# Gated sequence mixer followed by a top-2 mixture-of-experts feed-forward

A Trainium2 kernel in raw Bass, and a series of changes to it. Each change is traced through the code, then its result is given.

The kernel loads 8192 tokens into `xacc` in four quarters, normalizes them on VectorE, and transposes them on TensorE, through PSUM, into `xnT`. A mixer then works on 16 groups of 512 tokens in steps spread over TensorE, ScalarE and VectorE, while router logits from `xnT` give each token two experts and two slots. GpSimd scatters the normalized rows into `xs_dram`. The expert loop takes 512-row tiles and splits weights and activations into a rounded part and a remainder (`whi`, `wlo`, `xhi`, `xlo`) before three matmuls are summed in PSUM. Results go to `ys_dram`, are gathered with addition into `xacc` and are stored; explicit semaphores order all of it.

## The inputs

The reference program's inputs, by name, type and shape:

~~~text
L0_attn_x: float32 [32, 256, 128]
L0_attn_W_in: float32 [512, 128]
L0_attn_conv_w: float32 [256, 1, 4]
L0_attn_conv_b: float32 [256]
L0_attn_W_x: float32 [288, 256]
L0_attn_W_dt: float32 [256, 256]
L0_attn_b_dt: float32 [256]
L0_attn_A_log: float32 [256, 16]
L0_attn_D: float32 [256]
L0_attn_W_out: float32 [128, 256]
L0_ffn_w_gate: float32 [128, 8]
L0_ffn_w1: float32 [8, 128, 256]
L0_ffn_w3: float32 [8, 128, 256]
L0_ffn_w2: float32 [8, 256, 128]
~~~

## The kernel

This version passes the check below. Parts that the changes do not touch are left out, as marked.

~~~python
import concourse.bass as bass
from concourse import mybir
from contextlib import ExitStack
F32 = mybir.dt.float32
F32R = mybir.dt.float32r
I32 = mybir.dt.int32
U32 = mybir.dt.uint32
ALU = mybir.AluOpType
ACT = mybir.ActivationFunctionType
AX_X = mybir.AxisListType.X
P = 128
BATCH, SEQ, D = 32, 256, 128
TOKENS = BATCH * SEQ
TILES = TOKENS // P
GROUP = 512
GROUPS = TOKENS // GROUP
GT = GROUP // P
SPG = GROUP // SEQ
INNER, STATE, TAPS = 256, 16, 4
HALVES = INNER // P
EXPERTS, HID, TOP_K = 8, 256, 2
SLOTS = 512
PAIRS = TOKENS * TOP_K
MOE_TILES = (PAIRS + EXPERTS * (SLOTS - 1)) // SLOTS
EPS = 1e-5
QUARTERS = 4
FILLED = 16 * 2 * GT
QT = TILES // QUARTERS
ROW = D + EXPERTS
STEPS_A = 7
EXP_CAP = 40.0
SLOT3 = 3
REGION = TOKENS + SLOTS
CHUNKS = ((0, 1), (1, 2), (3, 1))
SETUP_AT = (5, 7, 9)
GATHERS = (0, 1, 2, 6, 7, 3, 4, 5)
EARLY = (6, 7)
STORES = (0, 1, 2, 3, 4, 6, 5, 7)
CHAIN = 7
def block_kernel(nc, x, W_in, conv_w, conv_b, W_x, W_dt, b_dt, A_log, D_skip, W_out,
                 w_gate, w1, w3, w2, out):
    xs_dram = nc.dram_tensor("moe_in", (EXPERTS * REGION, ROW), F32, kind="Internal").ap()
    ys_dram = nc.dram_tensor("moe_out", (MOE_TILES * SLOTS, D), F32, kind="Internal").ap()
    ctx = ExitStack()
    with ctx:
        def sb(name, shape, dt=F32):
            return ctx.enter_context(nc.sbuf_tensor(name, shape, dt))
        def pb(name):
            return ctx.enter_context(nc.psum_tensor(name, [P, 2 * GROUP], F32))
        def sem(name):
            return ctx.enter_context(nc.semaphore(name))
        xacc = sb("xacc", [P, TILES, D])
        xnT = sb("xnT", [P, TOKENS])
        xn = sb("xn", [P, TILES * ROW])
# ... lines 55 to 87 left out
        thg = sb("thg", [P, SLOT3, 2, GROUP])
        whi = sb("whi", [P, 2, 2 * HID], F32R)
        wlo = sb("wlo", [P, 2, 2 * HID], F32R)
        xhi = sb("xhi", [P, 2, SLOTS], F32R)
        xlo = sb("xlo", [P, 2, SLOTS], F32R)
        def in_xn(at, n):
            return xn[:, at:at + n]
        w13 = [in_xn(512 * b, 512) for b in range(2)]
        w2b = [in_xn(1024 + 256 * b, 256) for b in range(2)]
# ... lines 97 to 100 left out
        def flat(t):
            return t.rearrange("p a b -> p (a b)")
# ... lines 103 to 121 left out
        row_f = flat(al[:, :, :])[:, 960:960 + MOE_TILES]
        skip = flat(al[:, :, :])[:, 1000:1008]
        pad_f = flat(al[:, :, :])[:, 1008:1016]
        move = flat(al[:, :, :])[:, 1016:1024]
        st = flat(gbuf[:, :, :])[:, 0:QT * 6].rearrange("p (j s) -> p j s", s=6)
        mv = flat(gbuf[:, :, :])[:, 128:128 + QT * 2].rearrange("p (j s) -> p j s", s=2)
        var = flat(gbuf[:, :, :])[:, 192:192 + QT]
        std = flat(gbuf[:, :, :])[:, 224:224 + QT]
        rst = flat(gbuf[:, :, :])[:, 256:256 + QT]
        nrt = flat(gbuf[:, :, :])[:, 288:288 + QT]
        def je(t):
            return t.rearrange("p (j e) -> p j e", e=EXPERTS)
        L = je(hbuf[:, 0, :])
        L2 = je(hbuf[:, 1, :])
        oh1 = je(ybuf[:, 0, :])
        oh2 = je(ybuf[:, 1, :])
        msk = je(y2[:, 0, :])
        tmp = je(y2[:, 1, :])
        tot = je(sz[:, 2, 0, :])
        inc = je(sz[:, 2, 1, :])
        m1 = gbuf[:, 1, 0:64]
        m2 = gbuf[:, 1, 64:128]
        c1 = gbuf[:, 1, 128:192]
        sf = gbuf[:, 1, 192:320].rearrange("p (k j) -> p k j", k=TOP_K)
        dlt = gbuf[:, 1, 320:384]
        den = gbuf[:, 1, 384:448]
        prob = flat(xc[:, 2, :, :])[:, 936:936 + 64]
        cmp_m = flat(xc[:, 2, :, :])[:, 0:EXPERTS * 16].rearrange("p (e m) -> p e m", e=EXPERTS)
        cmp_t = flat(xc[:, 2, :, :])[:, 128:128 + MOE_TILES * EXPERTS].rearrange("p (t e) -> p t e", e=EXPERTS)
        cmp_s = flat(xc[:, 2, :, :])[:, 512:512 + MOE_TILES * EXPERTS].rearrange("p (t e) -> p t e", e=EXPERTS)
        tail = flat(xc[:, 2, :, :])[:, 896:896 + MOE_TILES]
        PA, PB, PC, PD = pb("PA"), pb("PB"), pb("PC"), pb("PD")
        s_x = [sem(f"s_x_{q}") for q in range(QUARTERS)]
        s_wg = sem("s_wg")
        s_wld = sem("s_wld")
        s_zrow = sem("s_zrow")
        s_fill = sem("s_fill")
        s_cst = sem("s_cst")
        s_wtp = sem("s_wtp")
        s_wcp = sem("s_wcp")
        s_dve = sem("s_dve")
        s_var = sem("s_var")
        s_std = sem("s_std")
        s_xn = sem("s_xn")
        s_xt = sem("s_xt")
        s_xnT = sem("s_xnT")
        s_lg = sem("s_lg")
        s_lcp = sem("s_lcp")
        s_msk = sem("s_msk")
        s_rk = sem("s_rk")
        s_dlt = sem("s_dlt")
        s_edl = sem("s_edl")
        s_slot = sem("s_slot")
        s_eid = sem("s_eid")
        s_back = sem("s_back")
        s_scat = sem("s_scat")
        s_xp = sem("s_xp")
        s_z = sem("s_z")
        s_tap0 = sem("s_tap0")
        s_taps = sem("s_taps")
        s_cv = sem("s_cv")
        s_xc = sem("s_xc")
        s_sz = sem("s_sz")
        s_u = sem("s_u")
        s_g = sem("s_g")
        s_abs = sem("s_abs")
        s_exp = sem("s_exp")
# ... lines 189 to 204 left out
        s_xhi = sem("s_xhi")
        s_xlo = sem("s_xlo")
        s_h1 = sem("s_h1")
        s_h3 = sem("s_h3")
        s_sil = sem("s_sil")
        s_hid = sem("s_hid")
        s_y = sem("s_y")
        s_yc = sem("s_yc")
        s_pe = sem("s_pe")
        s_ps = sem("s_ps")
        s_got = [sem(f"s_got_{k}") for k in range(GROUPS // 2)]
        s_store = sem("s_store")
        x_q = x.rearrange("b l d -> (b l) d").rearrange("(q j p) d -> q p j d", q=QUARTERS, p=P)
        out_t = out.rearrange("b l d -> (b l) d").rearrange("(j p) d -> p j d", p=P)
        ys_tile = ys_dram.rearrange("(t j p) d -> p t j d", p=P, j=GT)
        ctx.enter_context(nc.allow_non_contiguous_dma(reason="three vectors of 256 elements"))
        block = ctx.enter_context(nc.Block())
        def mixer(eng, step, first, last):
            def whole(g):
                step(g, g % SLOT3, g + 1 < GROUPS, 0 <= g < GROUPS, 1 <= g <= GROUPS, g >= 2)
            start = max(first, 2)
            for g in range(first, min(start, last)):
                whole(g)
            turns = max(min(last, GROUPS - 1) - start, 0) // SLOT3
            if turns:
                with eng.Fori(0, turns) as i:
                    for k in range(SLOT3):
                        step(i * SLOT3 + (start + k), (start + k) % SLOT3, True, True, True, True)
            for g in range(start + turns * SLOT3, last):
                whole(g)
        @block.sync
        def _(sp):
            for q in range(QUARTERS):
                sp.dma_start(xacc[:, q * QT:(q + 1) * QT, :], x_q[q]).then_inc(s_x[q], 16)
                if q == 0:
                    sp.dma_start(wg[:, :], w_gate).then_inc(s_wg, 16)
            sp.dma_start(win_raw, W_in.rearrange("(a p) h -> p a h", p=P)).then_inc(s_wld, 16)
            sp.dma_start(wdt_raw, W_dt.rearrange("(a p) k -> p a k", p=P)).then_inc(s_wld, 16)
            sp.dma_start(wx_raw, W_x[2 * STATE:, :].rearrange("(a p) i -> p a i", p=P)).then_inc(s_wld, 16)
            sp.dma_start(wxB, W_x[0:STATE, :]).then_inc(s_wld, 16)
            sp.dma_start(wxC, W_x[STATE:2 * STATE, :]).then_inc(s_wld, 16)
            sp.dma_start(wo_raw, W_out).then_inc(s_wld, 16)
            sp.dma_start(cw[:, :, :], conv_w.rearrange("(c p) o k -> p c (o k)", p=P)).then_inc(s_wld, 16)
            sp.dma_start(cb[:, :], conv_b.rearrange("(c p) -> p c", p=P)).then_inc(s_wld, 16)
            sp.dma_start(bdt[:, :], b_dt.rearrange("(c p) -> p c", p=P)).then_inc(s_wld, 16)
            sp.dma_start(dsk[:, :], D_skip.rearrange("(c p) -> p c", p=P)).then_inc(s_wld, 16)
            def entry(table, t, last):
                at = slice(t, t + 1) if isinstance(t, int) else bass.ds(t, 1)
                return sp.value_load(table[0:1, at], min_val=0, max_val=last)
            def load_up(t, b, first):
                e = entry(eid_i, t, EXPERTS - 1)
                row = entry(src_i, t, EXPERTS * REGION - SLOTS)
                if not first:
                    sp.wait_ge(s_whi, t - 1)
                    sp.wait_ge(s_wlo, t - 1)
                dst = w13[b].rearrange("p (a h) -> p a h", a=2)
                sp.dma_start(dst[:, 0, :], w1[bass.ds(e, 1)].rearrange("e d h -> d (e h)")).then_inc(s_w13[b], 16)
                sp.dma_start(dst[:, 1, :], w3[bass.ds(e, 1)].rearrange("e d h -> d (e h)")).then_inc(s_w13[b], 16)
                if not first:
                    sp.wait_ge(s_T, t - 1)
                    sp.wait_ge(s_pe, t - 1)
                sp.dma_start(xs[b],
                             xs_dram[bass.ds(row, SLOTS), :].rearrange("(j p) d -> p j d", p=P)).then_inc(s_xs[b], 16)
            def load_down(t, b, first):
                e = entry(eid_i, t, EXPERTS - 1)
                if not first:
                    sp.wait_ge(s_y, t - 1)
                sp.dma_start(w2b[b].rearrange("p (o k d) -> p o k d", o=1, k=HALVES),
                             w2[bass.ds(e, 1)].rearrange("e (k p) d -> p e k d", p=P)).then_inc(s_w2[b], 16)
            def store(t, b):
                sp.wait_ge(s_yc, t + 1)
                dst = ys_tile[:, t:t + 1] if isinstance(t, int) else ys_tile[:, bass.ds(t, 1)]
                sp.dma_start(dst, yo[b].rearrange("p (o j d) -> p o j d", o=1, j=GT)).then_inc(s_ys[b], 16)
            sp.wait_ge(s_eid, 1)
            sp.wait_ge(s_zrow, 1)
            for e in range(EXPERTS):
                row = entry(pad_i, e, EXPERTS * REGION - SLOTS)
                sp.dma_start(xs_dram[bass.ds(row, SLOTS), :].rearrange("(j p) d -> p j d", p=P),
                             zrow[:, :, :].broadcast_to([P, GT, ROW])).then_inc(s_fill, 16)
            sp.wait_ge(s_fill, 16 * EXPERTS)
            sp.wait_ge(s_scat, 16 * TOP_K * TILES)
            load_up(0, 0, True)
            load_down(0, 0, True)
            load_up(1, 1, True)
            load_down(1, 1, True)
            load_up(2, 0, False)
            load_up(3, 1, False)
# ... lines 292 to 307 left out
            for k in STORES:
                sp.wait_ge(s_add, 2 * k + 3)
                sp.wait_ge(s_got[k], FILLED * TOP_K)
                at = slice(2 * k * GT, (2 * k + 2) * GT)
                sp.dma_start(out_t[:, at], xacc[:, at]).then_inc(s_store, 16)
            sp.wait_ge(s_store, 16 * (GROUPS // 2))
        @block.gpsimd
        def _(gp):
            gp.memset(ident[:, :], 0.0).then_inc(s_cst, 1)
            gp.memset(tri, 0.0).then_inc(s_cst, 1)
            gp.memset(ones_pp, 1.0).then_inc(s_cst, 1)
            gp.memset(inv16, 1.0 / STATE).then_inc(s_cst, 1)
            gp.memset(ones64, 1.0).then_inc(s_cst, 1)
            gp.iota(iot[:, 0:128], [[0, EXPERTS], [SLOTS, 16]], base=0, channel_multiplier=0).then_inc(s_cst, 1)
            gp.iota(iot[:, 128:128 + EXPERTS], [[-1, EXPERTS]], base=EXPERTS, channel_multiplier=0).then_inc(s_cst, 1)
            gp.iota(iot[:, 256:256 + MOE_TILES], [[1, MOE_TILES]], base=0, channel_multiplier=0).then_inc(s_cst, 1)
            gp.iota(iot[:, 320:320 + EXPERTS], [[REGION, EXPERTS]], base=0, channel_multiplier=0).then_inc(s_cst, 1)
            gp.wait_ge(s_cst, 9)
            gp.affine_select(out=ident[:, :], in_=ident[:, :], compare_op=ALU.not_equal, fill=1.0,
                             base=0, pattern=[[-1, P]], channel_multiplier=1).then_inc(s_cst, 1)
            gp.affine_select(out=tri, in_=tri, compare_op=ALU.is_ge, fill=1.0,
                             base=0, pattern=[[-1, P]], channel_multiplier=1).then_inc(s_cst, 1)
            for n, (q0, qn) in enumerate(CHUNKS):
                gp.wait_ge(s_slot, n + 1)
                for j in range(q0 * QT, (q0 + qn) * QT):
                    for k in range(TOP_K):
                        gp.indirect_dma_start(xs_dram, bass.IndirectOffsetOnAxis(ap=slot_u[:, k, j:j + 1], axis=0),
                                              xn_row[:, j, :], None).then_inc(s_scat, 16)
            def step(t, n, b, more):
                gp.wait_ge(s_whi, t + 1)
                if not (isinstance(t, int) and t < 2):
                    gp.wait_ge(s_h3, t - 1)
                gp.tensor_tensor(wlo[:, b, :], w13[b], whi[:, b, :].bitcast(F32), ALU.subtract).then_inc(s_wlo, 1)
            step(0, 0, 0, True)
            step(1, 0, 1, True)
            with gp.Fori(0, (MOE_TILES - 3) // 2) as i:
                step(i * 2 + 2, i + 1, 0, True)
                step(i * 2 + 3, i + 1, 1, True)
            step(MOE_TILES - 1, 0, 0, False)
            gp.wait_ge(s_ys[0], 16 * ((MOE_TILES + 1) // 2))
            gp.wait_ge(s_ys[1], 16 * (MOE_TILES // 2))
            def gather(k, c):
                if c:
                    gp.wait_ge(s_got[k], FILLED)
                elif k not in EARLY:
                    gp.wait_ge(s_add, 2 * k + 3)
                for tile in range(2 * k * GT, 2 * (k + 1) * GT):
                    gp.indirect_dma_start(
                        xacc[:, tile, :], None, ys_dram,
                        bass.IndirectOffsetOnAxis(ap=back_u[:, c, tile:tile + 1], axis=0),
                        compute_op=ALU.add).then_inc(s_got[k], 16)
            for n, k in enumerate(GATHERS):
                gather(k, 0)
                if n:
                    gather(GATHERS[n - 1], 1)
            gather(GATHERS[-1], 1)
        @block.tensor
        def _(pe):
            def setup(r):
                if r == 0:
# ... lines 368 to 370 left out
                    for kb in range(2):
                        for ob in range(2):
                            at = 512 + kb * 256 + ob * 128
                            last = pe.transpose(PB[:, at:at + P], wdt_raw[:, ob, kb * P:(kb + 1) * P], ident[:, :])
                elif r == 1:
                    pe.wait_ge(s_wcp, 2)
                    for ib in range(2):
                        pe.transpose(PB[:, ib * P:(ib + 1) * P], wo_raw[:, ib * P:(ib + 1) * P], ident[:, :])
                    for n, rows in enumerate((wxB, wxC)):
                        for ib in range(2):
                            at = 512 + (n * 2 + ib) * P
                            last = pe.matmul(PB[:, at:at + P], rows[:, ib * P:(ib + 1) * P], inv16, start=True, stop=True)
                else:
                    pe.wait_ge(s_wcp, 4)
                    for ib in range(2):
# ... lines 386 to 391 left out
            def logits(g):
                pe.wait_ge(s_xnT, g + 1)
                q = g * GT // QT
                if q >= 2:
                    pe.wait_ge(s_lcp, q - 1)
                for j in range(GT * g, GT * g + GT):
                    at = (q + 1) % 2 * 512 + j * EXPERTS
                    last = pe.matmul(PC[:, at:at + EXPERTS], xnT[:, j * P:(j + 1) * P],
                                     wg[:, :], start=True, stop=True)
                last.then_inc(s_lg, 1)
            def ranks(n):
                q0, qn = CHUNKS[n]
                pe.wait_ge(s_msk, n + 1)
                m = msk[:, q0 * QT:(q0 + qn) * QT, :].rearrange("p j e -> p (j e)")
                at, to = q0 * QT * EXPERTS, (q0 + qn) * QT * EXPERTS
                pe.matmul(PD[:, at:to], tri, m, start=True, stop=True).then_inc(s_rk, 1)
                pe.matmul(PD[:, 512 + at:512 + to], ones_pp, m, start=True, stop=True).then_inc(s_rk, 1)
            def mix(g, slot, a, b, c, d):
                static = isinstance(g, int)
                if a:
                    src = xnT[:, bass.ds(g * GROUP + GROUP, GROUP)] if not static else \
                        xnT[:, (g + 1) * GROUP:(g + 2) * GROUP]
                    if not (static and g + 1 < 1):
                        pe.wait_ge(s_taps, g + 1)
                    for c_ in range(HALVES):
                        last = pe.matmul(PA[:, c_ * GROUP:(c_ + 1) * GROUP], WinT[:, c_ * P:(c_ + 1) * P], src,
                                         start=True, stop=True)
                    last.then_inc(s_xp, 1)
                if d:
                    pe.wait_ge(s_y2, g - 1)
                    if b:
                        pe.wait_ge(s_sz, g + 1)
                    else:
                        pe.wait_ge(s_add, g - 1)
                    for j in range(GT):
# ... lines 427 to 430 left out
                if b:
                    pe.wait_ge(s_xc, g + 1)
                    if not (static and g < 1):
                        pe.wait_ge(s_dt, g)
                    else:
                        pe.wait_ge(s_lcp, QUARTERS)
                    for c_ in range(HALVES):
# ... lines 438 to 441 left out
                if a:
                    if not (static and g + 1 < 1):
                        pe.wait_ge(s_sz, g + 1)
                    if d:
                        pe.wait_ge(s_add, g)
                    for c_ in range(HALVES):
                        last = pe.matmul(PB[:, c_ * GROUP:(c_ + 1) * GROUP],
                                         WinT[:, INNER + c_ * P:INNER + (c_ + 1) * P], src, start=True, stop=True)
                    last.then_inc(s_z, 1)
                if b:
                    if not (static and g < 1):
                        pe.wait_ge(s_thg, g)
                    else:
                        pe.wait_ge(s_slot, len(CHUNKS))
                    for n in range(2):
# ... lines 457 to 460 left out
            for g in range(GROUPS):
# ... lines 462 to 464 left out
                for j in range(GT):
                    t = g * GT + j
                    at = (g % 2) * 512 + j * P
                    last = pe.transpose(PA[:, at:at + P], xn_row[:, t, 0:D], ident[:, :])
                last.then_inc(s_xt, 1)
                if g * GT % QT:
                    logits(g - 1)
                if (g + 1) * GT % QT == 0:
                    logits(g)
                if g in SETUP_AT:
                    setup(SETUP_AT.index(g))
                for n, (q0, qn) in enumerate(CHUNKS):
                    if g == min(q0 + qn + 1, QUARTERS) * QT // GT - 1:
                        if n == len(CHUNKS) - 1:
                            pe.wait_ge(s_xnT, GROUPS)
                            pe.wait_ge(s_wcp, 8)
                            mixer(pe, mix, -1, 0)
                        ranks(n)
            pe.sem_inc(s_out, 1)
            mixer(pe, mix, 0, STEPS_A)
            def transp(t, n, b, first):
                pe.wait_ge(s_xs[b], n * 16 + 16)
                if not first:
                    pe.wait_ge(s_xhi, t)
                    pe.wait_ge(s_xlo, t)
                for j in range(GT):
                    last = pe.transpose(PD[:, j * P:(j + 1) * P], xs[b][:, j, 0:D], ident[:, :])
                last.then_inc(s_T, 1)
            def up(t, b, first):
                pe.wait_ge(s_wlo, t + 1)
                pe.wait_ge(s_xhi, t + 1)
                for m, (ps, free, done) in enumerate(((PA, s_sil, s_h1), (PB, s_hid, s_h3))):
                    if not first:
                        pe.wait_ge(free, t)
                    for c_ in range(HALVES):
                        at = m * HID + c_ * P
                        o = ps[:, c_ * SLOTS:(c_ + 1) * SLOTS]
                        pe.matmul(o, whi[:, b, at:at + P], xhi[:, b, :], start=True, stop=False)
                        pe.matmul(o, wlo[:, b, at:at + P], xhi[:, b, :], start=False, stop=False)
                        pe.wait_ge(s_xlo, t + 1)
                        last = pe.matmul(o, whi[:, b, at:at + P], xlo[:, b, :], start=False, stop=True)
                    last.then_inc(done, 1)
            def down(t, n, b, first):
                pe.wait_ge(s_hid, t + 1)
                pe.wait_ge(s_w2[b], n * 16 + 16)
                if not first:
                    pe.wait_ge(s_yc, t)
                for j in range(GT):
                    for k in range(HALVES):
                        last = pe.matmul(PD[:, 512 + j * D:512 + (j + 1) * D],
                                         hid[b][:, k * SLOTS + j * P:k * SLOTS + (j + 1) * P],
                                         w2b[b][:, k * D:(k + 1) * D], start=(k == 0), stop=(k == 1))
                last.then_inc(s_y, 1)
            pe.wait_ge(s_thg, STEPS_A)
            pe.wait_ge(s_taps, STEPS_A + 1)
            pe.wait_ge(s_sz, STEPS_A + 1)
            pe.wait_ge(s_add, STEPS_A - 1)
            transp(0, 0, 0, True)
            up(0, 0, True)
            transp(1, 0, 1, False)
            up(1, 1, False)
            transp(2, 1, 0, False)
            down(0, 0, 0, True)
            with pe.Fori(0, (MOE_TILES - 3) // 2) as i:
                up(i * 2 + 2, 0, False)
                transp(i * 2 + 3, i + 1, 1, False)
                down(i * 2 + 1, i, 1, False)
                up(i * 2 + 3, 1, False)
                transp(i * 2 + 4, i + 2, 0, False)
                down(i * 2 + 2, i + 1, 0, False)
            t = MOE_TILES - 1
            up(t, 0, False)
            down(t - 1, (t - 1) // 2, 1, False)
            down(t, t // 2, 0, False)
# ... lines 539 to 543 left out
        def _(act):
            act.preload_act_table_set("sqrt_and_others")
            def setup(r):
# ... lines 547 to 550 left out
                elif r == 1:
                    act.activation(WoT[:, :, :], PB[:, 0:256].rearrange("p (a b) -> p a b", a=2), ACT.Copy,
                                   scale=-0.125).then_inc(s_wcp, 1)
                    act.activation(WgB[:, :, :], PB[:, 512:1024].rearrange("p (a b) -> p a b", a=4),
                                   ACT.Copy).then_inc(s_wcp, 1)
                else:
                    act.activation(Wc[:, :, :], PB[:, 0:512].rearrange("p (a b) -> p a b", a=2),
                                   ACT.Copy).then_inc(s_wcp, 1)
# ... lines 559 to 561 left out
            def softmax_exp(n):
                q0, qn = CHUNKS[n]
                J = slice(q0 * QT, (q0 + qn) * QT)
                act.preload_act_table_set("natural_log_exp_and_others")
                act.wait_ge(s_dlt, n + 1)
                act.activation(den[:, J], dlt[:, J], ACT.Exp).then_inc(s_edl, 1)
# ... lines 568 to 579 left out
            def mix(g, slot, a, b, c, d):
# ... lines 581 to 584 left out
                if a:
                    act.wait_ge(s_xp, g + 2)
                    if not (static and g + 1 < 1):
                        act.wait_ge(s_xc, g + 1)
                    for c_ in range(HALVES):
# ... lines 590 to 592 left out
                if c:
                    act.wait_ge(s_dt, g)
                    if not (static and g < 2):
                        act.wait_ge(s_ch, g * CHAIN - 2 * CHAIN + 1)
                    for c_ in range(HALVES):
# ... lines 598 to 600 left out
                    act.wait_ge(s_th, g)
                    if not (static and g < 2):
                        act.wait_ge(s_ch, g * CHAIN - 2 * CHAIN + 5)
                    act.activation(al[:, :, :], th[:, :, :], ACT.Copy, bias=0.5, scale=0.5).then_inc(s_al, 1)
                if b:
                    act.preload_act_table_set("natural_log_exp_and_others")
                    act.wait_ge(s_u, g + 1)
                    if not (static and g < 1):
                        act.wait_ge(s_th, g)
                    for c_ in range(HALVES):
# ... lines 611 to 634 left out
            def round_w(t, n, b, first):
                act.wait_ge(s_w13[b], n * 32 + 32)
                if not first:
                    act.wait_ge(s_h3, t - 1)
                act.activation(whi[:, b, :], w13[b], ACT.Copy).then_inc(s_whi, 1)
            def round_x(t, b):
                act.wait_ge(s_T, t + 1)
                act.activation(xhi[:, b, :], PD[:, 0:512], ACT.Copy).then_inc(s_xhi, 1)
            def gate(t, first):
                act.wait_ge(s_h1, t + 1)
                if not first:
                    act.wait_ge(s_hid, t)
                act.activation(sil, PA[:, :], ACT.Silu).then_inc(s_sil, 1)
            def tile_step(t, n, b, more):
                if more:
                    round_w(t + 1, n + b, 1 - b, False)
                gate(t, False)
                if more:
                    round_x(t + 1, 1 - b)
            round_w(0, 0, 0, True)
            round_x(0, 0)
            round_w(1, 0, 1, True)
            gate(0, True)
            round_x(1, 1)
            round_w(2, 1, 0, False)
            gate(1, False)
            round_x(2, 0)
            round_w(3, 1, 1, False)
            gate(2, False)
            round_x(3, 1)
            with act.Fori(0, (MOE_TILES - 5) // 2) as i:
                tile_step(i * 2 + 3, i + 1, 1, True)
                tile_step(i * 2 + 4, i + 2, 0, True)
            t = MOE_TILES - 2
            tile_step(t, t // 2, 1, True)
            tile_step(t + 1, (t + 1) // 2, 0, False)
            mixer(act, mix, STEPS_A, GROUPS + 2)
        @block.vector
        def _(ve):
            count = [0]
            def link(ins):
                count[0] += 1
                ins.then_inc(s_dve, 1)
                ve.wait_ge(s_dve, count[0])
            ve.memset(zrow[:, :, :], 0.0).then_inc(s_zrow, 1)
            ve.sem_inc(s_add, 1)
            def statistics(q):
                ve.wait_ge(s_x[q], 16)
                for j in range(QT):
                    last = ve.bn_stats(st[:, j, :], xacc[:, q * QT + j, :])
                link(last)
                for j in range(QT):
                    last = ve.bn_aggr(mv[:, j, :], st[:, j, :])
                link(last)
                ve.tensor_scalar(var, mv[:, :, 1], EPS, None, ALU.add).then_inc(s_var, 1)
                ve.wait_ge(s_var, q + 1)
                ve.wait_ge(s_std, q + 1)
                link(ve.reciprocal(rst, std))
                link(ve.tensor_tensor(nrt, rst, rst, ALU.mult))
                link(ve.tensor_tensor(nrt, nrt, var, ALU.mult))
                link(ve.tensor_scalar(nrt, nrt, -0.5, 1.5, ALU.mult, ALU.add))
                link(ve.tensor_tensor(rst, rst, nrt, ALU.mult))
            def scale(q):
                for j in range(QT):
                    t = q * QT + j
                    last = ve.tensor_scalar(xn_row[:, t, 0:D], xacc[:, t, :], mv[:, j, 0:1], rst[:, j:j + 1],
                                            ALU.subtract, ALU.mult)
                    if j % GT == GT - 1:
                        last.then_inc(s_xn, 1)
                ve.wait_ge(s_xn, (q + 1) * QT // GT)
            def norm(q):
                statistics(q)
                scale(q)
            def pick(logit, best, oh, t_, c_, shape):
                rev_b = rev.unsqueeze(1).broadcast_to(shape)
                link(ve.reduce_max(best, logit, AX_X))
                link(ve.tensor_tensor(t_, logit, best.unsqueeze(2).broadcast_to(shape), ALU.is_equal))
                link(ve.tensor_tensor(t_, t_, rev_b, ALU.mult))
                link(ve.reduce_max(c_, t_, AX_X))
                link(ve.tensor_tensor(oh, rev_b, c_.unsqueeze(2).broadcast_to(shape), ALU.is_equal))
            def take_logits(q):
                ve.wait_ge(s_lg, (q + 1) * QT // GT)
                at, Q = (q + 1) % 2 * 512, slice(q * QT, (q + 1) * QT)
                ve.tensor_copy(L[:, Q, :], je(PC[:, at:at + 512])[:, Q, :]).then_inc(s_lcp, 1)
            def chunk(n):
                q0, qn = CHUNKS[n]
                return q0 * QT, qn * QT, slice(q0 * QT, (q0 + qn) * QT)
            def choose(n):
                j0, jn, J = chunk(n)
                shape = [P, jn, EXPERTS]
                ve.wait_ge(s_lcp, (j0 + jn) // QT)
                pick(L[:, J, :], m1[:, J], oh1[:, J, :], tmp[:, J, :], c1[:, J], shape)
                link(ve.scalar_tensor_tensor(L2[:, J, :], oh1[:, J, :], -3.0e38, L[:, J, :], ALU.mult, ALU.add))
                pick(L2[:, J, :], m2[:, J], oh2[:, J, :], tmp[:, J, :], c1[:, J], shape)
                ve.tensor_tensor(msk[:, J, :], oh1[:, J, :], oh2[:, J, :], ALU.add).then_inc(s_msk, 1)
                ve.tensor_tensor(dlt[:, J], m2[:, J], m1[:, J], ALU.subtract).then_inc(s_dlt, 1)
            def place(n):
# ... lines 732 to 735 left out
                for e in range(EXPERTS):
                    before = inc[:, j0 - 1, e:e + 1] if j0 else 0.0
                    last = ve.tensor_tensor_scan(inc[:, J, e], ones64[:, 0:jn], tot[:, J, e], before, ALU.mult, ALU.add)
                link(last)
# ... lines 740 to 753 left out
            def chain(g, slot, part):
                prv = (slot + 2) % SLOT3
                gates = thg[:, prv]
                def step(ins):
                    ins.then_inc(s_ch, 1)
                def after(n):
                    ve.wait_ge(s_ch, g * CHAIN - CHAIN + n)
# ... lines 761 to 776 left out
                elif part == 3:
                    after(5)
                    step(ve.scalar_tensor_tensor(ybuf[:, :, :], gates[:, 1:2, :].broadcast_to([P, HALVES, GROUP]), 1.0,
                                                 hbuf[:, :, :], ALU.add, ALU.mult))
                else:
                    after(6)
                    for c_ in range(HALVES):
# ... lines 784 to 789 left out
            def softplus(g):
                ve.wait_ge(s_ln, g + 1)
                for c_ in range(HALVES):
                    last = ve.scalar_tensor_tensor(ebuf[:, c_, :], PC[:, c_ * GROUP:(c_ + 1) * GROUP],
                                                   nbdt[:, c_:c_ + 1], ebuf[:, c_, :], ALU.max, ALU.add)
                last.then_inc(s_dt, 1)
            def tap(g, j, c_):
                if c_ == 0:
                    if j == 1:
                        ve.wait_ge(s_tap0, g + 2)
                    else:
                        ve.wait_ge(s_cv, g * 2 + j + 1)
                a_v = acc[:, c_, :].rearrange("p (s l) -> p s l", s=SPG)[:, :, j:SEQ]
                p_v = PA[:, c_ * GROUP:(c_ + 1) * GROUP].rearrange("p (s l) -> p s l", s=SPG)
                ins = ve.scalar_tensor_tensor(a_v, p_v[:, :, 0:SEQ - j], cw[:, c_, TAPS - 1 - j:TAPS - j],
                                              a_v, ALU.mult, ALU.add)
                if c_ == HALVES - 1:
                    ins.then_inc(s_taps if j == TAPS - 1 else s_cv, 1)
            def add_out(g):
                static = isinstance(g, int)
                ve.wait_ge(s_out, g)
                if static and (g - 2) // 2 in EARLY:
                    ve.wait_ge(s_got[(g - 2) // 2], FILLED * TOP_K)
                at = bass.ds(g * GT - 2 * GT, GT) if not static else slice((g - 2) * GT, (g - 1) * GT)
                ve.tensor_tensor(xacc[:, at, :], PB[:, 0:GROUP].rearrange("p (j d) -> p j d", j=GT),
                                 xacc[:, at, :], ALU.add).then_inc(s_add, 1)
            def mix(g, slot, a, b, c, d):
                if a:
# ... lines 818 to 841 left out
            def mix_before_experts(g, slot, a, b, c, d):
                tap(g, 1, 0)
                tap(g, 1, 1)
                add_out(g)
                chain(g, slot, 0)
                for j in (2, 3):
                    tap(g, j, 0)
                    tap(g, j, 1)
                softplus(g)
# ... lines 851 to 906 left out
            def low(t, b, first):
                ve.wait_ge(s_xhi, t + 1)
                if not first:
                    ve.wait_ge(s_h3, t - 1)
                ve.tensor_tensor(xlo[:, b, :], PD[:, 0:512], xhi[:, b, :].bitcast(F32), ALU.subtract).then_inc(s_xlo, 1)
            def glu(t, b, first):
                ve.wait_ge(s_h3, t + 1)
                ve.wait_ge(s_sil, t + 1)
                if not first:
                    ve.wait_ge(s_y, t - 1)
                ve.tensor_tensor(hid[b], sil, PB[:, :], ALU.mult).then_inc(s_hid, 1)
            def own_p(t, n, b):
                ve.wait_ge(s_xs[b], n * 16 + 16)
                if not (isinstance(t, int) and t == 0):
                    ve.wait_ge(s_ps, t)
                at = slice(t, t + 1) if isinstance(t, int) else bass.ds(t, 1)
                ve.tensor_tensor(slot_pe[:, :, :], xs[b][:, :, D:ROW],
                                 tile_oh[:, at, :].broadcast_to([P, GT, EXPERTS]), ALU.mult).then_inc(s_pe, 1)
            def sum_p(t, b):
                ve.wait_ge(s_pe, t + 1)
                if not (isinstance(t, int) and t < 2):
                    ve.wait_ge(s_yc, t - 1)
                ve.reduce_sum(slot_p[:, b, :], slot_pe[:, :, :], AX_X).then_inc(s_ps, 1)
            def scale_y(t, n, b, first):
                ve.wait_ge(s_y, t + 1)
                ve.wait_ge(s_ps, t + 1)
                if not first:
                    ve.wait_ge(s_ys[b], n * 16)
                ve.tensor_tensor(yo[b].rearrange("p (j d) -> p j d", j=GT),
                                 PD[:, 512:1024].rearrange("p (j d) -> p j d", j=GT),
                                 slot_p[:, b, :].unsqueeze(2).broadcast_to([P, GT, D]), ALU.mult).then_inc(s_yc, 1)
            def tile_step_v(t, n, b, early=False, last=False):
                glu(t, b, early)
                if not last:
                    low(t + 1, 1 - b, early and t == 0)
                    own_p(t + 1, n + b, 1 - b)
                if not (early and t == 0):
                    scale_y(t - 1, n + b - 1, 1 - b, early or (isinstance(t, int) and t < 3))
                if not last:
                    sum_p(t + 1, 1 - b)
# ... lines 947 to 963 left out
_INS = ['L0_attn_x', 'L0_attn_W_in', 'L0_attn_conv_w', 'L0_attn_conv_b', 'L0_attn_W_x', 'L0_attn_W_dt',
        'L0_attn_b_dt', 'L0_attn_A_log', 'L0_attn_D', 'L0_attn_W_out', 'L0_ffn_w_gate', 'L0_ffn_w1',
        'L0_ffn_w3', 'L0_ffn_w2']
_OUTS = [((BATCH, SEQ, D), 'float32')]
def kernel(**inputs):
# ... lines 969 to 974 left out
    for name in _INS:
        a = _np.ascontiguousarray(inputs[name])
        arrays[f"in_{name}_dram"] = a
        args.append(nc.dram_tensor(f"in_{name}_dram", a.shape, _mybir.dt.from_np(a.dtype), kind="ExternalInput").ap())
    for i, (shape, dtype) in enumerate(_OUTS):
        dt = _mybir.dt.from_np(_np.dtype(dtype))
        args.append(nc.dram_tensor(f"out_{i}_dram", shape, dt, kind="ExternalOutput").ap())
# ... lines 982 to 985 left out
~~~

## The check

Each version is built for the chip and then run in the instruction-level simulator with its race detector on. The run must end, and the outputs must be finite and agree with the reference within bounds. A version can fail by a data race (a PSUM bank conflict among them), a semaphore race, a deadlock, NaN or inf, wrong values, a read of memory that it has not written, or a refusal by the build. The simulator fills memory that was never written with NaN and refuses most reads of bytes that still belong to an earlier tile.

## Change 1, to the kernel above

~~~diff
--- before.py
+++ after.py
@@ -496,13 +496,14 @@
                 for m, (ps, free, done) in enumerate(((PA, s_sil, s_h1), (PB, s_hid, s_h3))):
                     if not first:
                         pe.wait_ge(free, t)
-                    for c_ in range(HALVES):
-                        at = m * HID + c_ * P
-                        o = ps[:, c_ * SLOTS:(c_ + 1) * SLOTS]
-                        pe.matmul(o, whi[:, b, at:at + P], xhi[:, b, :], start=True, stop=False)
-                        pe.matmul(o, wlo[:, b, at:at + P], xhi[:, b, :], start=False, stop=False)
-                        pe.wait_ge(s_xlo, t + 1)
-                        last = pe.matmul(o, whi[:, b, at:at + P], xlo[:, b, :], start=False, stop=True)
+                    out_c = [ps[:, c_ * SLOTS:(c_ + 1) * SLOTS] for c_ in range(HALVES)]
+                    w_c = [slice(m * HID + c_ * P, m * HID + (c_ + 1) * P) for c_ in range(HALVES)]
+                    for o, at in zip(out_c, w_c):
+                        pe.matmul(o, whi[:, b, at], xhi[:, b, :], start=True, stop=False)
+                        pe.matmul(o, wlo[:, b, at], xhi[:, b, :], start=False, stop=False)
+                    pe.wait_ge(s_xlo, t + 1)
+                    for o, at in zip(out_c, w_c):
+                        last = pe.matmul(o, whi[:, b, at], xlo[:, b, :], start=False, stop=True)
                     last.then_inc(done, 1)
             def down(t, n, b, first):
                 pe.wait_ge(s_hid, t + 1)
~~~

In `up`, the first two matmuls of both halves are now issued before a single wait on `s_xlo`, and the `xlo` matmuls of both halves follow it. Two things are to be checked: whether the two accumulation groups open together in `out_c` lie in separate PSUM banks, and whether the one wait on `s_xlo` precedes every read of `xlo[:, b, :]`.

`PA`, `PB`, `PC` and `PD` are each `[P, 2 * GROUP]` in `F32`, 4 KiB per partition, and together fill PSUM's 16 KiB, so each begins on a bank boundary. `out_c[0]` is columns 0 to 511 and `out_c[1]` columns 512 to 1023: one 2 KiB bank each. The Trainium skill's page "PSUM — Partial Sum Buffer" states that a starting matmul clears written bits only in its output's bank, and that PSUM writes land in issue order. The second half's `start=True` leaves the first half's bits set, so the first half's `xlo` matmul adds to its two earlier products.

The four matmuls above `pe.wait_ge(s_xlo, t + 1)` read only `whi`, `wlo` and `xhi`, covered by the waits at the top of `up`. Both `xlo` matmuls stand below it. `low` raises `s_xlo` once per tile and itself needs `s_xhi` at `t + 1` and `s_h3` at `t - 1`, which earlier work supplies, so the wait ends after tile t's write. `last` is the second half's final matmul, so one increment of `done` covers all six.

Verdict: it passes the check.

Result: the version passed the check.

## Change 2, on top of change 1

~~~diff
--- before.py
+++ after.py
@@ -152,6 +152,7 @@
         tail = flat(xc[:, 2, :, :])[:, 896:896 + MOE_TILES]
         PA, PB, PC, PD = pb("PA"), pb("PB"), pb("PC"), pb("PD")
         s_x = [sem(f"s_x_{q}") for q in range(QUARTERS)]
+        s_x0 = sem("s_x0")
         s_wg = sem("s_wg")
         s_wld = sem("s_wld")
         s_zrow = sem("s_zrow")
@@ -235,7 +236,11 @@
         @block.sync
         def _(sp):
             for q in range(QUARTERS):
-                sp.dma_start(xacc[:, q * QT:(q + 1) * QT, :], x_q[q]).then_inc(s_x[q], 16)
+                if q == 0:
+                    sp.dma_start(xacc[:, 0:QT // 2, :], x_q[q][:, 0:QT // 2]).then_inc(s_x0, 16)
+                    sp.dma_start(xacc[:, QT // 2:QT, :], x_q[q][:, QT // 2:QT]).then_inc(s_x[q], 16)
+                else:
+                    sp.dma_start(xacc[:, q * QT:(q + 1) * QT, :], x_q[q]).then_inc(s_x[q], 16)
                 if q == 0:
                     sp.dma_start(wg[:, :], w_gate).then_inc(s_wg, 16)
             sp.dma_start(win_raw, W_in.rearrange("(a p) h -> p a h", p=P)).then_inc(s_wld, 16)
~~~

The load of the first quarter of `xacc` is split into two DMAs, the first half signalling the new `s_x0` and the second half `s_x[0]`. Two things are to be checked: whether the slices of `xacc` and `x_q[0]` in the two DMAs together cover the quarter, and whether every read of `xacc[:, 0:QT // 2, :]` is ordered after that half's DMA has landed.

`TILES` is 64 and `QT` is 16, so `QT // 2` is 8. The first DMA writes tiles 0 to 7 of `xacc` from `x_q[q][:, 0:QT // 2]`, and the second writes tiles 8 to 15 from `x_q[q][:, QT // 2:QT]`. Both sides use equal bounds on the `j` axis, so each of the quarter's 16 tiles is written once from its own source.

`statistics(0)` reads tiles 0 to 7 after `ve.wait_ge(s_x[q], 16)`, and that semaphore belongs to the second DMA. SP issues both DMAs, first half ahead, and the slowest dimension of every side is the `p` axis of 128, so each is split over all 16 engines. The Trainium skill's page "DMA: Bandwidth & Descriptors" states that each engine consumes its ring in order and that its semaphore increment lands only after every earlier write from that engine. The 16 increments of `s_x[0]` therefore come from 16 engines whose shares of the first half have landed. `scale(0)` uses the `mv` and `rst` of `statistics(0)` on the same in-order engine, so it follows that wait too. The gathers and the store of tiles 0 to 7 come after `s_add` at 3, past two `add_out` calls, and `add_out` waits on `s_out`, which PE raises after `pe.wait_ge(s_xnT, GROUPS)`.

Verdict: it passes the check.

Result: the version passed the check.

## Change 3, on top of change 2

~~~diff
--- before.py
+++ after.py
@@ -685,8 +685,10 @@
             ve.memset(zrow[:, :, :], 0.0).then_inc(s_zrow, 1)
             ve.sem_inc(s_add, 1)
             def statistics(q):
-                ve.wait_ge(s_x[q], 16)
+                ve.wait_ge(s_x[q] if q else s_x0, 16)
                 for j in range(QT):
+                    if q == 0 and j == QT // 2:
+                        ve.wait_ge(s_x[q], 16)
                     last = ve.bn_stats(st[:, j, :], xacc[:, q * QT + j, :])
                 link(last)
                 for j in range(QT):
~~~

For the first quarter, `statistics` now waits on `s_x0` before its `bn_stats` loop and on `s_x[0]` when the loop reaches `QT // 2`. Two things are to be checked: whether `s_x0` at 16 covers every tile of `xacc` read before the second wait, and whether all later reads of the quarter, those in `scale` included, come after both waits.

In the version it starts from, SP's first DMA writes `xacc[:, 0:QT // 2, :]` and signals `s_x0`; `QT` is 16, so these are tiles 0 to 7. For q = 0 the expression `s_x[q] if q else s_x0` picks `s_x0`, and passes j = 0 to 7 read exactly those tiles. The DMA adds 16 in full only when all its data has landed, so the first wait covers all eight reads.

At j = 8 the guard issues `ve.wait_ge(s_x[q], 16)` before `bn_stats` of tile 8, and the second DMA, tiles 8 to 15, supplies that 16. Both DMAs stand at the top of SP's stream with no wait ahead of them, so both waits end. VectorE's queue is strict FIFO: `bn_aggr` and then `scale(0)`, which needs `mv` and `rst`, follow both. `add_out` waits on `s_out`, which PE raises after `pe.wait_ge(s_xnT, GROUPS)`, and the gathers into tiles 0 to 15 wait for `s_add` at 3 and 5, past two and four `add_out` calls. Every later access of the quarter is behind both waits.

Verdict: it passes the check.

Result: the version passed the check.

## Change 4, to the kernel above

~~~diff
--- before.py
+++ after.py
@@ -152,6 +152,7 @@
         tail = flat(xc[:, 2, :, :])[:, 896:896 + MOE_TILES]
         PA, PB, PC, PD = pb("PA"), pb("PB"), pb("PC"), pb("PD")
         s_x = [sem(f"s_x_{q}") for q in range(QUARTERS)]
+        s_x0 = sem("s_x0")
         s_wg = sem("s_wg")
         s_wld = sem("s_wld")
         s_zrow = sem("s_zrow")
@@ -235,7 +236,11 @@
         @block.sync
         def _(sp):
             for q in range(QUARTERS):
-                sp.dma_start(xacc[:, q * QT:(q + 1) * QT, :], x_q[q]).then_inc(s_x[q], 16)
+                if q == 0:
+                    sp.dma_start(xacc[:, 0:QT // 2, :], x_q[q][:, 0:QT // 2]).then_inc(s_x0, 16)
+                    sp.dma_start(xacc[:, QT // 2:QT, :], x_q[q][:, QT // 2:QT]).then_inc(s_x[q], 16)
+                else:
+                    sp.dma_start(xacc[:, q * QT:(q + 1) * QT, :], x_q[q]).then_inc(s_x[q], 16)
                 if q == 0:
                     sp.dma_start(wg[:, :], w_gate).then_inc(s_wg, 16)
             sp.dma_start(win_raw, W_in.rearrange("(a p) h -> p a h", p=P)).then_inc(s_wld, 16)
@@ -679,8 +684,10 @@
             ve.memset(zrow[:, :, :], 0.0).then_inc(s_zrow, 1)
             ve.sem_inc(s_add, 1)
             def statistics(q):
-                ve.wait_ge(s_x[q], 16)
+                ve.wait_ge(s_x[q] if q else s_x0, 16)
                 for j in range(QT):
+                    if q == 0 and j == QT // 2:
+                        ve.wait_ge(s_x[q], 16)
                     last = ve.bn_stats(st[:, j, :], xacc[:, q * QT + j, :])
                 link(last)
                 for j in range(QT):
~~~

The first quarter's load into `xacc` becomes two DMAs signalling `s_x0` and `s_x[0]`, and `statistics` waits on each before reading that half. Two things are to be checked: whether the split at `QT // 2` falls on the same tile in the DMAs and in the `bn_stats` loop, and whether every other reader of the quarter is ordered after both semaphores.

With `TILES` 64 and `QUARTERS` 4, `QT` is 16. SP's two DMAs divide the quarter at `QT // 2`, which is 8: `xacc[:, 0:QT // 2, :]` signals `s_x0`, and `xacc[:, QT // 2:QT, :]` signals `s_x[0]`. The `bn_stats` loop for q = 0 waits for `s_x0` at 16, reads tiles 0 to 7, then meets `j == QT // 2` and waits for `s_x[0]` at 16 before tile 8. Each semaphore serves one DMA and 16 is its full count, so each read finds its half landed. Quarters 1 to 3 keep one DMA and one wait on `s_x[q]`.

`scale(0)` reads all 16 tiles together with `mv` and `rst`, which `statistics(0)` produces on the same strict-FIFO engine after both waits. `add_out` needs `s_out`, raised by PE after `pe.wait_ge(s_xnT, GROUPS)`, when all 16 groups have been normalized and transposed. Gathers into tiles 0 to 7 and 8 to 15 need `s_add` at 3 and 5; `ve.sem_inc(s_add, 1)` gives one, so two and four `add_out` calls come first. The output stores wait for `s_add` and `s_got`. All these accesses therefore follow both loads.

Verdict: it passes the check.

Result: the version passed the check.
